# A change to a kernel

A Trainium2 kernel in raw Bass. Each change is traced through the code before it is run; then its result is given, and at the end why.

## The inputs

From the reference program:

~~~python
kernel_name = 'mk_rec_standalone_d1_rec_r8_585824'
_drawn_inputs = setup_inputs
def setup_inputs(seed: int=0):
    np.random.seed(seed)
    _w = jnp.asarray
    def _rec_inputs():
        import jax
        import jax.numpy as jnp
        _rk = jax.random.key(seed)
        r_x = -0.000154596 + 0.999967 * jax.random.normal(jax.random.fold_in(_rk, 1), (2048, 64, 128), jnp.float32)
        return r_x
    r_x = _rec_inputs()
    def _L0_rec_setup():
        import jax, jax.numpy as jnp
        import numpy as np
        B, F, E = (2048, 64, 128)
        ATT_D, HEADS = (32, 4)
        def _split_heads(t):
            b, f, _ = t.shape
            return t.reshape(b, f, HEADS, ATT_D).transpose(2, 0, 1, 3)
        key = jax.random.key(seed)
        k0, k1, k2, k3, k4 = jax.random.split(key, 5)
        return {'x': jax.random.normal(k0, (B, F, E), dtype=jnp.float32), 'W_query': jax.random.normal(k1, (E, ATT_D * HEADS), dtype=jnp.float32) * 0.05, 'W_key': jax.random.normal(k2, (E, ATT_D * HEADS), dtype=jnp.float32) * 0.05, 'W_value': jax.random.normal(k3, (E, ATT_D * HEADS), dtype=jnp.float32) * 0.05, 'W_res': jax.random.normal(k4, (E, ATT_D * HEADS), dtype=jnp.float32) * 0.05}
    _L0_rec_all = _L0_rec_setup()
    _L0_rec_in = {k: v for k, v in _L0_rec_all.items() if k in ('W_query', 'W_key', 'W_value', 'W_res')}
    del _L0_rec_all
    return {'r_x': r_x, 'L0_rec_W_query': _L0_rec_in['W_query'], 'L0_rec_W_key': _L0_rec_in['W_key'], 'L0_rec_W_value': _L0_rec_in['W_value'], 'L0_rec_W_res': _L0_rec_in['W_res']}
def setup_inputs(seed=0):
    import zlib
    import numpy as np
    out = dict(_drawn_inputs(seed))
    spreads = {}
    factors = {}
    for name, (base, spread) in spreads.items():
        noise = np.random.default_rng([zlib.crc32(name.encode()), seed]).standard_normal(out[name].shape)
        drawn = base * np.exp(spread * noise) if base else spread * noise
        out[name] = jnp.asarray(drawn.astype(out[name].dtype))
    for name, factor in factors.items():
        out[name] = (out[name] * factor).astype(out[name].dtype)
    return out
~~~

## The kernel

This version passes the check below.

~~~python
from contextlib import ExitStack
import concourse.bass as bass
from concourse import mybir
F32 = mybir.dt.float32
F32R = mybir.dt.float32r
ALU = mybir.AluOpType
ACT = mybir.ActivationFunctionType
AX_X = mybir.AxisListType.X
P = 128
HEADS = 4
D = 32
F = 64
PAIRS = 2
SEQS = 2
TILES = 4
HALF = 2
BANK = 512
TOK = TILES * P
HTOK = HALF * P
VW = D + 1
OW = D + 2
O_AT = TILES * F
RING = 4
def attention_program(nc, x, w_query, w_key, w_value, w_res, out):
    B, _, E = x.shape
    COLS = HEADS * D
    assert E == P and COLS == P and x.shape[1] == F and F * SEQS == P
    N = B // (SEQS * TILES)
    assert N * SEQS * TILES == B and N % RING == 0 and N >= 3 * RING
    x_bodies = x.rearrange("(n u s) f e -> n (s f) u e", u=TILES, s=SEQS)
    out_bodies = out.rearrange("(n u s) f e -> n (s f) u e", u=TILES, s=SEQS)
    with ExitStack() as ctx:
        def sb(name, shape, dt=F32):
            return ctx.enter_context(nc.sbuf_tensor(name, shape, dt))
        def banks(name, n=1):
            return ctx.enter_context(nc.psum_tensor(name, [P, n * BANK], F32))
        def sem(name):
            return ctx.enter_context(nc.semaphore(name))
        ident = sb("ident", [P, P])
        w_raw = sb("w_raw", [P, 4, COLS])
        w_hi = sb("w_hi", [P, 4, COLS], F32R)
        w_lo = sb("w_lo", [P, 4, COLS], F32R)
        x_in = sb("x_in", [P, 2, TILES, E])
        x_hi = [sb(f"x_hi{n}", [P, TOK], F32R) for n in range(RING)]
        x_lo = [sb(f"x_lo{n}", [P, TOK], F32R) for n in range(RING)]
        y = sb("y", [P, 2, TILES, COLS])
        qk = sb("qk", [P, 2, 2, HTOK])
        vr = [sb(f"vr{n}", [P, 2, 4, HALF, PAIRS, VW]) for n in range(RING)]
        v_rows = [sb(f"v_rows{n}", [P, 2, HALF, PAIRS, VW]) for n in range(2)]
        row_max = sb("row_max", [P, HEADS * TILES])
        shifted = sb("shifted", [P, TILES, HEADS, F])
        probs = sb("probs", [P, TILES, HEADS, F])
        probs_t = sb("probs_t", [P, 2, HALF * PAIRS, P])
        inv_sum = sb("inv_sum", [P, HEADS, TILES])
        attn = sb("attn", [P, 2, TILES, HEADS, D])
        ps_so = banks("ps_so", HEADS)
        ps_x, ps_qk, ps_vr, ps_pt = banks("ps_x"), banks("ps_qk"), banks("ps_vr"), banks("ps_pt")
        w_loaded = sem("w_loaded")
        x_loaded = [sem(f"x_loaded{n}") for n in range(2)]
        y_stored = [sem(f"y_stored{n}") for n in range(2)]
        v_moved = [sem(f"v_moved{n}") for n in range(2)]
        ident_zero, ident_ready = sem("ident_zero"), sem("ident_ready")
        ones_ready = sem("ones_ready")
        whi_ready, wlo_ready = sem("whi_ready"), sem("wlo_ready")
        xt_done, xhi_ready, xlo_ready = sem("xt_done"), sem("xhi_ready"), sem("xlo_ready")
        s_done, max_ready, shifted_ready, probs_ready = sem("s_done"), sem("max_ready"), sem("shifted_ready"), sem("probs_ready")
        o_done, inv_ready, attn_ready, y_ready = sem("o_done"), sem("inv_ready"), sem("attn_ready"), sem("y_ready")
        qk_done, qk_ready = sem("qk_done"), sem("qk_ready")
        vr_done, vr_ready = sem("vr_done"), sem("vr_ready")
        pt_done, pt_ready, sum_ready = sem("pt_done"), sem("pt_ready"), sem("sum_ready")
        block = ctx.enter_context(nc.Block())
        def run(step):
            for i in range(N + 2):
                step(i, i % RING)
        def has(i):
            return 0 <= i < N
        def halves(i, a):
            return i * 2 + a + 1
        def dma_count(i, n, each):
            return (i - n % 2) * (8 * each) + 16 * each
        @block.sync
        def _(sp):
            def load(i, n):
                sp.dma_start(x_in[:, n % 2], x_bodies[i]).then_inc(x_loaded[n % 2], 16)
            def step(i, n):
                if has(i + 4):
                    sp.wait_ge(xt_done, i + 3)
                    load(i + 4, n)
                if has(i):
                    sp.wait_ge(vr_ready, halves(i, 1))
                    if has(i - 2):
                        sp.wait_ge(o_done, i - 1)
                    for j in range(2):
                        other = slice((1 - j) * F, (2 - j) * F)
                        sp.dma_start(
                            v_rows[n % 2][j * F:(j + 1) * F].rearrange("k a t p d -> k a (t p d)"),
                            vr[n][other, :, j].rearrange("k a t p d -> k a (t p d)"),
                        ).then_inc(v_moved[n % 2], 16)
                if has(i - 2):
                    sp.wait_ge(y_ready, i - 1)
                    sp.dma_start(out_bodies[i - 2], y[:, n % 2]).then_inc(y_stored[n % 2], 16)
            for i in range(4):
                if i >= 2:
                    sp.wait_ge(xt_done, i - 1)
                load(i, i)
            run(step)
            for n in range(2):
                sp.wait_ge(y_stored[n], 8 * N)
        @block.gpsimd
        def _(pool):
            def step(i, n):
                if has(i - 2):
                    pool.wait_ge(attn_ready, i - 1)
                    if has(i - 4):
                        pool.wait_ge(y_stored[n % 2], dma_count(i - 4, n, 1))
                    for a in range(2):
                        nc.gpsimd.tensor_tensor(
                            y[:, n % 2, a * HALF:(a + 1) * HALF].rearrange("k t (p j d) -> k j (t p) d", j=2, d=D),
                            attn[:, n % 2, a * HALF:(a + 1) * HALF].rearrange("k t (p j) d -> k j (t p) d", j=2),
                            vr[(n + 2) % RING][:, a, 2:4, :, :, 0:D].rearrange("k j t p d -> k j (t p) d"),
                            ALU.add).then_inc(sum_ready, 1)
                    pool.wait_ge(sum_ready, halves(i - 2, 1))
                    nc.gpsimd.tensor_scalar(y[:, n % 2], y[:, n % 2], 0.0, None, ALU.max).then_inc(y_ready, 1)
            nc.gpsimd.memset(ident[:, :], 0.0).then_inc(ident_zero, 1)
            for n in range(RING):
                last = nc.gpsimd.memset(vr[n][:, :, :, :, :, :], 1.0)
            last.then_inc(ones_ready, 1)
            pool.wait_ge(ident_zero, 1)
            nc.gpsimd.affine_select(out=ident[:, :], in_=ident[:, :], compare_op=ALU.not_equal, fill=1.0, base=0,
                                    pattern=[[-1, P]], channel_multiplier=1).then_inc(ident_ready, 1)
            run(step)
        @block.tensor
        def _(pe):
            def transpose_x(i, n):
                pe.wait_ge(x_loaded[n % 2], dma_count(i, n, 1))
                if has(i - 1):
                    pe.wait_ge(xlo_ready, i)
                for u in range(TILES):
                    last = nc.tensor.transpose(ps_x[:, u * P:(u + 1) * P], x_in[:, n % 2, u, :], ident[:, :])
                last.then_inc(xt_done, 1)
            def project_qk(i, n, a):
                pe.wait_ge(xlo_ready, i + 1)
                if a == 1 or has(i - 1):
                    pe.wait_ge(qk_ready, halves(i, a) - 1)
                tok = slice(a * HTOK, (a + 1) * HTOK)
                for w in range(2):
                    ps = ps_qk[:, w * HTOK:(w + 1) * HTOK]
                    nc.tensor.matmul(ps, w_hi[:, w, :], x_hi[n][:, tok], start=True, stop=False)
                    nc.tensor.matmul(ps, w_lo[:, w, :], x_hi[n][:, tok], start=False, stop=False)
                    last = nc.tensor.matmul(ps, w_hi[:, w, :], x_lo[n][:, tok], start=False, stop=True)
                last.then_inc(qk_done, 1)
            def project_vr(i, n, a):
                if a == 1 or has(i - 1):
                    pe.wait_ge(vr_ready, halves(i, a) - 1)
                w_vr_hi = w_hi[:, 2:4, :].rearrange("p w c -> p (w c)")
                w_vr_lo = w_lo[:, 2:4, :].rearrange("p w c -> p (w c)")
                for t in range(HALF):
                    ps = ps_vr[:, t * 2 * COLS:(t + 1) * 2 * COLS]
                    tok = slice((a * HALF + t) * P, (a * HALF + t + 1) * P)
                    nc.tensor.matmul(ps, x_hi[n][:, tok], w_vr_hi, start=True, stop=False)
                    nc.tensor.matmul(ps, x_hi[n][:, tok], w_vr_lo, start=False, stop=False)
                    last = nc.tensor.matmul(ps, x_lo[n][:, tok], w_vr_hi, start=False, stop=True)
                last.then_inc(vr_done, 1)
            def score(i):
                pe.wait_ge(qk_ready, halves(i, 1))
                for u in range(TILES):
                    for s in range(SEQS):
                        for h in range(HEADS):
                            a, b = u // HALF, u % HALF * SEQS + s
                            rows, at = slice(h * D, (h + 1) * D), h * BANK + u * F
                            last = nc.tensor.matmul(
                                ps_so[s * F:(s + 1) * F, at:at + F], qk[rows, a, 0, b * F:(b + 1) * F],
                                qk[rows, a, 1, b * F:(b + 1) * F], start=True, stop=True)
                last.then_inc(s_done, 1)
            def transpose_probs(i, a):
                if a == 1 or has(i - 1):
                    pe.wait_ge(pt_ready, halves(i, a) - 1)
                for t in range(HALF):
                    for p in range(PAIRS):
                        c, pair = t * PAIRS + p, probs[:, a * HALF + t, p * 2:p * 2 + 2, :].rearrange("q j f -> q (j f)")
                        last = nc.tensor.transpose(ps_pt[:, c * P:(c + 1) * P], pair, ident[:, :])
                last.then_inc(pt_done, 1)
            def weigh_values(i, n, a):
                pe.wait_ge(pt_ready, halves(i, a))
                if a == 0:
                    pe.wait_ge(v_moved[n % 2], dma_count(i, n, 2))
                for t in range(HALF):
                    for p in range(PAIRS):
                        for j in range(2):
                            for s in range(SEQS):
                                rows = slice(j * F, (j + 1) * F)
                                at = (p * 2 + j) * BANK + O_AT + (a * HALF + t) * OW
                                v = vr[n][rows, a, j, t, p, :] if s == j else v_rows[n % 2][rows, a, t, p, :]
                                last = nc.tensor.matmul(
                                    ps_so[s * F:(s + 1) * F, at:at + VW],
                                    probs_t[rows, a, t * PAIRS + p, s * F:(s + 1) * F],
                                    v, start=True, stop=True)
                return last
            def step(i, n):
                if 0 < i <= N:
                    pe.wait_ge(shifted_ready, i)
                if has(i - 3):
                    pe.wait_ge(attn_ready, i - 2)
                if has(i - 2):
                    weigh_values(i - 2, (n + 2) % RING, 0)
                    weigh_values(i - 2, (n + 2) % RING, 1).then_inc(o_done, 1)
                if has(i):
                    score(i)
                if has(i - 1):
                    pe.wait_ge(probs_ready, i)
                    transpose_probs(i - 1, 0)
                if has(i + 1):
                    project_qk(i + 1, (n + 1) % RING, 0)
                if has(i):
                    project_vr(i, n, 0)
                if has(i - 1):
                    transpose_probs(i - 1, 1)
                if has(i + 1):
                    project_qk(i + 1, (n + 1) % RING, 1)
                if has(i + 2):
                    transpose_x(i + 2, n)
                if has(i):
                    project_vr(i, n, 1)
            pe.wait_ge(ident_ready, 1)
            transpose_x(0, 0)
            pe.wait_ge(wlo_ready, 1)
            project_qk(0, 0, 0)
            project_qk(0, 0, 1)
            transpose_x(1, 1)
            run(step)
        @block.scalar
        def _(act):
            def copy_qk(i, a):
                act.wait_ge(qk_done, halves(i, a))
                if has(i - 1):
                    act.wait_ge(s_done, i)
                nc.scalar.copy(qk[:, a].rearrange("p w t -> p (w t)"), ps_qk[:, :]).then_inc(qk_ready, 1)
            def copy_vr(i, n, a):
                act.wait_ge(vr_done, halves(i, a))
                if has(i - 4):
                    act.wait_ge(v_moved[n % 2], dma_count(i - 4, n, 2))
                    act.wait_ge(o_done, i - 3)
                    act.wait_ge(sum_ready, halves(i - 4, a))
                nc.scalar.copy(
                    vr[n][:, a, :, :, :, 0:D],
                    ps_vr[:, :].rearrange("k (t j p d) -> k j t p d", t=HALF, j=4, p=PAIRS)).then_inc(vr_ready, 1)
            def copy_pt(i, a):
                act.wait_ge(pt_done, halves(i, a))
                if has(i - 1):
                    act.wait_ge(o_done, i)
                nc.scalar.copy(probs_t[:, a].rearrange("p c q -> p (c q)"), ps_pt[:, :]).then_inc(pt_ready, 1)
            def step(i, n):
                if has(i - 1):
                    copy_pt(i - 1, 0)
                if has(i + 1):
                    copy_qk(i + 1, 0)
                if has(i):
                    copy_vr(i, n, 0)
                if has(i - 1):
                    copy_pt(i - 1, 1)
                if has(i + 1):
                    copy_qk(i + 1, 1)
                if has(i):
                    act.wait_ge(shifted_ready, i + 1)
                    if has(i - 1):
                        act.wait_ge(pt_done, halves(i - 1, 1))
                    nc.scalar.activation(probs[:, :].rearrange("q u h f -> q (u h f)"),
                                         shifted[:, :].rearrange("q u h f -> q (u h f)"),
                                         ACT.Exp).then_inc(probs_ready, 1)
                    copy_vr(i, n, 1)
            for w, weight in enumerate((w_query, w_key)):
                act.dma_start(w_raw[:, w, :], weight).then_inc(w_loaded, 16)
            for w, weight in ((2, w_value), (3, w_res)):
                for j in range(2):
                    act.dma_start(w_raw[:, w, j * F:(j + 1) * F].rearrange("e (p d) -> e p d", p=PAIRS),
                                  weight.rearrange("e (p j d) -> e j p d", p=PAIRS, j=2)[:, j]).then_inc(w_loaded, 16)
            act.wait_ge(w_loaded, 96)
            nc.scalar.copy(w_hi[:, :, :], w_raw[:, :, :]).then_inc(whi_ready, 1)
            act.wait_ge(ones_ready, 1)
            copy_qk(0, 0)
            copy_qk(0, 1)
            run(step)
        @block.vector
        def _(dve):
            def split_x(i, n):
                dve.wait_ge(xt_done, i + 1)
                if has(i - 4):
                    dve.wait_ge(vr_done, halves(i - 4, 1))
                nc.vector.tensor_copy(x_hi[n][:, :], ps_x[:, :]).then_inc(xhi_ready, 1)
                dve.wait_ge(xhi_ready, i + 1)
                nc.vector.tensor_tensor(x_lo[n][:, :], ps_x[:, :], x_hi[n][:, :].bitcast(F32),
                                        ALU.subtract).then_inc(xlo_ready, 1)
            def step(i, n):
                bank = ps_so[:, :].rearrange("q (h c) -> q h c", h=HEADS)
                scores = bank[:, :, 0:O_AT].rearrange("q h (u f) -> q h u f", f=F)
                heads = bank[:, :, O_AT:O_AT + TILES * OW].rearrange("q h (u d) -> q h u d", d=OW)
                if has(i):
                    dve.wait_ge(s_done, i + 1)
                    nc.vector.reduce_max(row_max[:, :].rearrange("q (h u) -> q h u", h=HEADS), scores,
                                         AX_X).then_inc(max_ready, 1)
                    dve.wait_ge(max_ready, i + 1)
                    if has(i - 1):
                        dve.wait_ge(probs_ready, i)
                    nc.vector.tensor_tensor(shifted[:, :].rearrange("q u h f -> q h u f"), scores,
                                            row_max[:, :].rearrange("q (h u) -> q h u", h=HEADS).unsqueeze(3)
                                            .to_broadcast([P, HEADS, TILES, F]),
                                            ALU.subtract).then_inc(shifted_ready, 1)
                if has(i - 2):
                    dve.wait_ge(o_done, i - 1)
                    nc.vector.reciprocal(inv_sum[:, :, :], heads[:, :, :, D]).then_inc(inv_ready, 1)
                    dve.wait_ge(inv_ready, i - 1)
                    if has(i - 4):
                        dve.wait_ge(sum_ready, halves(i - 4, 1))
                    nc.vector.tensor_tensor(
                        attn[:, n % 2].rearrange("q u h d -> q h u d"), heads[:, :, :, 0:D],
                        inv_sum[:, :, :].unsqueeze(3).to_broadcast([P, HEADS, TILES, D]),
                        ALU.mult).then_inc(attn_ready, 1)
                if has(i + 2):
                    split_x(i + 2, (n + 2) % RING)
            dve.wait_ge(whi_ready, 1)
            nc.vector.tensor_tensor(w_lo[:, :, :], w_raw[:, :, :], w_hi[:, :, :].bitcast(F32),
                                    ALU.subtract).then_inc(wlo_ready, 1)
            split_x(0, 0)
            split_x(1, 1)
            run(step)
_INS = ["r_x", "L0_rec_W_query", "L0_rec_W_key", "L0_rec_W_value", "L0_rec_W_res"]
def kernel(**inputs):
    import numpy as _np
    import concourse.bacc as _bacc
    from concourse import mybir as _mybir
    from concourse.bass_utils import run_bass_kernel_spmd as _run
    nc = _bacc.Bacc("TRN2", target_bir_lowering=False, num_devices=1)
    arrays, args = {}, []
    for name in _INS:
        a = _np.ascontiguousarray(inputs[name])
        arrays[f"in_{name}_dram"] = a
        args.append(nc.dram_tensor(f"in_{name}_dram", a.shape, _mybir.dt.from_np(a.dtype), kind="ExternalInput").ap())
    shape = inputs["r_x"].shape
    out = nc.dram_tensor("out_0_dram", shape, _mybir.dt.float32, kind="ExternalOutput").ap()
    attention_program(nc, *args, out)
    r = _run(nc, [arrays], core_ids=[0])
    return r.results[0]["out_0_dram"]
~~~

## The check

Each version is built for the chip and then run in the instruction-level simulator with its race detector on. The run must end, and the outputs must be finite and agree with the reference within bounds. A version can fail by a data race, a semaphore race, a deadlock, NaN or inf, wrong values, a read of memory that it has not written, or a refusal by the build. The simulator fills memory that was never written with NaN and refuses most reads of bytes that still belong to an earlier tile. The race detector takes semaphore waits and drains, with what follows from them, as order. Queue order serves between TensorE's matmuls and transposes, except in the row-tile case below; on another engine it does not order a compute instruction's write after an earlier compute instruction's read, whatever the distance. It also counts as data races, when nothing orders them, two engines on one PSUM bank and 32-partition quadrant, reads included; two matmuls from different row tiles of one tiling mode into one bank and quadrant; and two Pool instructions in which different Q7 cores both read or both write the same 16 partitions, the cores being counted from each operand's start partition. A wait on an engine's compute instruction covers its earlier compute instructions. Most reads of SBUF or PSUM bytes last written under another tensor's name are refused, padding included.

## Change 1, to the kernel above

~~~diff
--- before.py
+++ after.py
@@ -58,12 +58,12 @@
         w_loaded = sem("w_loaded")
         x_loaded = [sem(f"x_loaded{n}") for n in range(2)]
         y_stored = [sem(f"y_stored{n}") for n in range(2)]
-        v_moved = [sem(f"v_moved{n}") for n in range(2)]
         ident_zero, ident_ready = sem("ident_zero"), sem("ident_ready")
         ones_ready = sem("ones_ready")
         whi_ready, wlo_ready = sem("whi_ready"), sem("wlo_ready")
         xt_done, xhi_ready, xlo_ready = sem("xt_done"), sem("xhi_ready"), sem("xlo_ready")
         s_done, max_ready, shifted_ready, probs_ready = sem("s_done"), sem("max_ready"), sem("shifted_ready"), sem("probs_ready")
+        v_moved = sem("v_moved")
         o_done, inv_ready, attn_ready, y_ready = sem("o_done"), sem("inv_ready"), sem("attn_ready"), sem("y_ready")
         qk_done, qk_ready = sem("qk_done"), sem("qk_ready")
         vr_done, vr_ready = sem("vr_done"), sem("vr_ready")
@@ -86,16 +86,6 @@
                 if has(i + 4):
                     sp.wait_ge(xt_done, i + 3)
                     load(i + 4, n)
-                if has(i):
-                    sp.wait_ge(vr_ready, halves(i, 1))
-                    if has(i - 2):
-                        sp.wait_ge(o_done, i - 1)
-                    for j in range(2):
-                        other = slice((1 - j) * F, (2 - j) * F)
-                        sp.dma_start(
-                            v_rows[n % 2][j * F:(j + 1) * F].rearrange("k a t p d -> k a (t p d)"),
-                            vr[n][other, :, j].rearrange("k a t p d -> k a (t p d)"),
-                        ).then_inc(v_moved[n % 2], 16)
                 if has(i - 2):
                     sp.wait_ge(y_ready, i - 1)
                     sp.dma_start(out_bodies[i - 2], y[:, n % 2]).then_inc(y_stored[n % 2], 16)
@@ -121,6 +111,18 @@
                             ALU.add).then_inc(sum_ready, 1)
                     pool.wait_ge(sum_ready, halves(i - 2, 1))
                     nc.gpsimd.tensor_scalar(y[:, n % 2], y[:, n % 2], 0.0, None, ALU.max).then_inc(y_ready, 1)
+                if has(i):
+                    pool.wait_ge(vr_ready, halves(i, 1))
+                    if has(i - 2):
+                        pool.wait_ge(o_done, i - 1)
+                    if has(i - 2):
+                        pool.wait_ge(y_ready, i - 1)
+                    for j in range(2):
+                        other = slice((1 - j) * F, (2 - j) * F)
+                        nc.gpsimd.tensor_copy(
+                            v_rows[n % 2][j * F:(j + 1) * F].rearrange("k a t p d -> k a (t p d)"),
+                            vr[n][other, :, j].rearrange("k a t p d -> k a (t p d)")).then_inc(v_moved, 1)
+                        pool.wait_ge(v_moved, i * 2 + j + 1)
             nc.gpsimd.memset(ident[:, :], 0.0).then_inc(ident_zero, 1)
             for n in range(RING):
                 last = nc.gpsimd.memset(vr[n][:, :, :, :, :, :], 1.0)
@@ -183,7 +185,7 @@
             def weigh_values(i, n, a):
                 pe.wait_ge(pt_ready, halves(i, a))
                 if a == 0:
-                    pe.wait_ge(v_moved[n % 2], dma_count(i, n, 2))
+                    pe.wait_ge(v_moved, i * 2 + 2)
                 for t in range(HALF):
                     for p in range(PAIRS):
                         for j in range(2):
@@ -238,7 +240,7 @@
             def copy_vr(i, n, a):
                 act.wait_ge(vr_done, halves(i, a))
                 if has(i - 4):
-                    act.wait_ge(v_moved[n % 2], dma_count(i - 4, n, 2))
+                    act.wait_ge(v_moved, i * 2 - 6)
                     act.wait_ge(o_done, i - 3)
                     act.wait_ge(sum_ready, halves(i - 4, a))
                 nc.scalar.copy(
~~~

### Trace

1. The diff, hunk by hunk.
 - Declarations: the pair `v_moved[0..1]` becomes one semaphore `v_moved`.
 - SP: the block that issued two DMAs per body from `vr[n]` to `v_rows[n % 2]` goes, with its waits `vr_ready, halves(i, 1)` and `o_done, i - 1`.
 - Pool: at the end of each step with `has(i)`, two `tensor_copy` instructions do the move, with waits on `vr_ready`, `o_done`, `y_ready`, and on `v_moved` after each copy.
 - PE: `weigh_values` waits `v_moved >= i * 2 + 2`.
 - ACT: `copy_vr` waits `v_moved >= i * 2 - 6`.

2. Semaphore arithmetic. Pool alone increments `v_moved`, by 1 per copy. Body 0 leaves 2, body 1 leaves 4, body 100 leaves 202, body 255 leaves 512 (N = 2048/8 = 256).
 The wait after copy j is `i * 2 + j + 1`: for i = 0 that is 1 and 2, for i = 100 it is 201 and 202. These match.
 PE passes body i-2 as its own `i`. At step 2 it needs 2, and at step 102 it needs 202 for body 100.
 ACT at body 4 needs 2, at body 104 it needs 202: body i-4 has count 2(i-4)+2 = 2i-6. All three agree. One engine increments in order with each increment waited on, so no wait can be met by a different increment.

3. Operand legality. `vr[n]` is `[P, 2, 4, HALF, PAIRS, VW]`, so `vr[n][other, :, j]` is 64 x 2 x 2 x 2 x 33 and folds to 64 x 2 x 132, the last run contiguous. `v_rows[n % 2][j * F:(j + 1) * F]` folds to the same 64 x 2 x 132.
 Both are F32 in SBUF, and no PSUM operand reaches Pool. Partitions come from dim 0, starting at 0 or 64.
 Is an input at 64 with an output at 0 allowed? The copy has one input, so the Vector engine's two-input quadrant matter does not arise. The Trainium skill does not say that Pool operands must share a start partition, and the check counts cores from each operand's own start, which provides for such operands. A small risk of refusal remains here.

4. Pool against itself: for j = 0 core 0 reads partitions 64-79, which core 4 serves in a full-width instruction. For j = 1 core 0 writes 64-79, again core 4's in a full-width one. The Trainium skill's GPSIMD page states that consecutive Pool instructions are no barrier between cores, so every full-width neighbour needs a wait.
 - Trip i = 0: earlier instructions are the five memsets and `affine_select`. The copy waits `vr_ready >= 2`. That comes from ACT's second `copy_vr(0)`, which follows `vr_done` 2 from PE, and PE began with `pe.wait_ge(ident_ready, 1)`. So the `affine_select` and everything before it is complete. The ones column, memset by core 4 at 64-79 and read by core 0, is also covered by `act.wait_ge(ones_ready, 1)`.
 - Between j = 0 and j = 1: `pool.wait_ge(v_moved, i * 2 + j + 1)` separates them.
 - Trip i = 1: the previous instruction is copy j = 1 of body 0, already waited to 2.
 - Trip i = 2: two adds, a wait on `sum_ready`, then the relu. The relu reads and writes 64-79 through core 4. The added `pool.wait_ge(y_ready, i - 1)` is 1, and the relu of body 0 makes `y_ready` 1, so it is complete before the copy.
 - Trip i = 100: the relu of body 98 makes 99, and the wait is 99.
 - Next step's adds: they follow the wait on copy j = 1.
 - Steps 256 and 257: no copies. Full-width instructions use matching cores, and their y halves differ in `n % 2`.
 Every mismatched pair is separated.

5. Does the copy read finished data? Pool waits `vr_ready >= 2i + 2`, both halves of body i. ACT's copies fill columns 0:D, and column D keeps the memset 1.0, since `copy_vr` never writes it. The bytes are written under the names `vr{n}` and read under them.

6. Can the copy overwrite `v_rows` rows that PE still reads? Body i uses the buffer of body i-2. `weigh_values(i-2, ..., 1)` increments `o_done` to i-1, and the copy waits for i-1. At i = 2 that is 1; at i = 255 it is 254. Bodies 0 and 1 have no earlier reader.

7. Can ACT overwrite `vr[n]` while Pool still reads it? Body i+4 takes the slot. ACT waits `v_moved >= 2i + 2` for the copies, `o_done >= i + 1` for PE's reads, and `sum_ready, halves(i, a)` for the add. This is done in both halves.

8. What did the removed SP block order indirectly? PE's `weigh_values` reads `vr[n][rows, a, j, t, p, :]` directly, with no `vr_ready` wait of its own for that half; formerly the order came through the DMA as well as through `pt_ready`. Now `v_moved` 2i + 2 comes after Pool's wait on `vr_ready` 2i + 2, so the order holds. Pool's add reads `vr` of body i-2 two steps after Pool itself waited for it.
 On SP, loads keep `xt_done, i + 3`: load i+4 reuses the buffer of body i+2, whose transpose makes `xt_done` i+3. Stores keep `y_ready, i - 1`. Neither relied on the removed waits. `y_stored` remains one store at a time per semaphore, because Pool waits for store i-4 before producing `y` for i-2.

9. Can Pool's new position close a cycle? Pool at step i needs `attn_ready` i-1 (DVE step i, after PE's weigh at the start of PE step i), then `vr_ready` 2i+2 (PE's and ACT's last work of step i).
 Who needs Pool's step i? PE step i+2 for `v_moved`; ACT body i+4 for `v_moved`; ACT body i+2 for `sum_ready` of body i-2; DVE step i+2 for the same; SP's store in step i. All are later steps.
 In reverse, PE step i needs Pool step i-2, which ends on `vr_ready` 2i-2 from PE and ACT step i-2, already issued earlier in those queues. SP in step i waits for `xt_done` i+3, from PE step i, and body i+2's transpose needs a load issued earlier.
 First trips: Pool step 0 needs `vr_ready` 2, with nothing from Pool but the setup. Pool step 1 needs 4. PE step 2 needs `v_moved` 2, available after step 0.
 Last: Pool step 255 needs `vr_ready` 512, made at ACT step 255, and PE step 257 needs `v_moved` 512. The counts are met; the graph moves forward only.

10. Values. Copy j places the other half's rows of channel `j` on rows j*64, the same source and destination as the removed DMAs. The copy is F32 to F32, with no arithmetic change. Contention with the Vector engine's shared port costs time only.

11. Weighing. No fault was found. The riskiest access is the cross-core read of `vr[n]` at partitions 64-127 by cores 0-3, right after the full-width relu; `pool.wait_ge(y_ready, i - 1)` closes it, and at trip 0 the `ident_ready` to `vr_ready` chain does. The remaining doubt is a builder rule on Pool operands with differing start partitions. The forecast is a pass.

Verdict before the run: it passes the check (chance of passing: 92 in 100).

### Result

The version passed the check. It also gave the right result on a Trainium2 chip.

## Why change 1 passed

A near version failed with a data race:

~~~text
RaceCondition: Serialization hazard (Pool instruction with Q7 core 0 reading SBUF partitions 64-79 then Pool instruction with Q7 core 4 reading SBUF partitions 64-79): the earlier instruction is Pool instruction #14 and engine Pool is only synchronized with Pool instructions through #13 when the current instruction issues; two Q7 cores both reading, or both writing, the same 16 SBUF partitions at the same time can corrupt data and hang the Pool engine (seen on trn2 hardware). Make the Pool engine wait for the earlier instruction's completion before it issues the current one.
Earlier instruction:
[cut]
~~~

From that version to this one:

~~~diff
--- before.py
+++ after.py
@@ -116,10 +116,12 @@
                     if has(i - 2):
                         pool.wait_ge(o_done, i - 1)
+                    if has(i - 2):
+                        pool.wait_ge(y_ready, i - 1)
                     for j in range(2):
                         other = slice((1 - j) * F, (2 - j) * F)
-                        last = nc.gpsimd.tensor_copy(
+                        nc.gpsimd.tensor_copy(
                             v_rows[n % 2][j * F:(j + 1) * F].rearrange("k a t p d -> k a (t p d)"),
-                            vr[n][other, :, j].rearrange("k a t p d -> k a (t p d)"))
-                    last.then_inc(v_moved, 1)
+                            vr[n][other, :, j].rearrange("k a t p d -> k a (t p d)")).then_inc(v_moved, 1)
+                        pool.wait_ge(v_moved, i * 2 + j + 1)
             nc.gpsimd.memset(ident[:, :], 0.0).then_inc(ident_zero, 1)
             for n in range(RING):
@@ -184,5 +186,5 @@
                 pe.wait_ge(pt_ready, halves(i, a))
                 if a == 0:
-                    pe.wait_ge(v_moved, i + 1)
+                    pe.wait_ge(v_moved, i * 2 + 2)
                 for t in range(HALF):
                     for p in range(PAIRS):
@@ -239,5 +241,5 @@
                 act.wait_ge(vr_done, halves(i, a))
                 if has(i - 4):
-                    act.wait_ge(v_moved, i - 3)
+                    act.wait_ge(v_moved, i * 2 - 6)
                     act.wait_ge(o_done, i - 3)
                     act.wait_ge(sum_ready, halves(i - 4, a))
~~~

The moved copies run on Pool beside full-width instructions, and that is where the change could most easily break. By the settled core count, copy `j = 0` reads `vr[n][other, :, j]` at partitions 64 to 127, so core 0 reads 64-79. The adds and the relu span all partitions, so core 4 reads 64-79.

The message states the rule: two Q7 cores reading the same 16 partitions need a completion wait between them. The skill's GPSIMD page agrees that consecutive Pool instructions are no barrier between cores.

The near version incremented `v_moved` once, after the second copy, and Pool itself never waited on it. Its message has core 0 first and core 4 second. The likely pair is copy `j = 0` of body 1, then the first add of step 2: that add's `attn_ready` wait reaches back to body 0's copies only.

Here each copy ends in `.then_inc(v_moved, 1)` and `pool.wait_ge(v_moved, i * 2 + j + 1)` follows, so the next add finds both copies complete. In the other direction, relu then copy, `pool.wait_ge(y_ready, i - 1)` gives the order; its removal alone is not run.

PE's `i * 2 + 2` and ACT's `i * 2 - 6` match two increments per body.

The trace in hindsight. One sentence of step 9 is false: it lists SP's store in step `i` among the users of Pool's step `i` and then says that all are later steps, while that store is in the same step. It closes no cycle, since Pool's step `i` does not wait for it.

Step 4 decided it: it set core 0 against core 4 on 64-79 and closed copy-then-add with "they follow the wait on copy j = 1", the direction of the near version's message. Step 11 named the opposite direction, relu then copy, as riskiest; no printed run shows that one failing. The counts hold: for body 100, Pool ends at 202, PE waits for 202, and ACT at body 104 waits for 202.

The doubt in steps 3 and 11, whether Pool operands may start at 0 and 64, is settled for this copy: the build took it, and the chip run gave the right result.

To carry over. When work moves onto Pool with operands starting at partition 64, count the Q7 cores from each operand's start and look for a completion wait against the full-width Pool instruction before it and after it.
